# A change to a kernel

A Trainium2 kernel in Tile for eight cores. Each change is traced through the code before it is run; then its result is given, and at the end why.

## The inputs

From the reference program:

~~~python
kernel_name = 'mk_seq_preln_d1_jaxref_r4_b9e82a'
~~~

The reference program's inputs, by name, type and shape, before any split over the cores:

~~~text
L0_attn_qz: bfloat16 [4, 1024, 256]
L0_attn_ternary_factor_u: bfloat16 [1024, 256]
L0_attn_ternary_factor_v: bfloat16 [1024, 256]
L0_ffn_wq: bfloat16 [256, 256]
L0_ffn_wk: bfloat16 [256, 256]
L0_ffn_wv: bfloat16 [256, 256]
L0_ffn_wo: bfloat16 [256, 256]
L0_ffn_w1: bfloat16 [256, 1024]
L0_ffn_w2: bfloat16 [1024, 256]
L0_ffn_w3: bfloat16 [256, 1024]
L0_ffn_attn_norm_w: bfloat16 [256]
L0_ffn_ff_norm_w: bfloat16 [256]
L0_ffn_moe_norm_w: bfloat16 [256]
L0_ffn_router_w: bfloat16 [256, 8]
L0_ffn_ew1: bfloat16 [8, 256, 256]
L0_ffn_ew2: bfloat16 [8, 256, 256]
L0_ffn_ew3: bfloat16 [8, 256, 256]
~~~

## The kernel

This version passes the check below.

~~~python
import ml_dtypes
import numpy as np
import concourse.bass as bass
from concourse import mybir
from concourse.replica_groups import get_cc_xor_peer_info
BF = mybir.dt.bfloat16
F32 = mybir.dt.float32
ACTF = mybir.ActivationFunctionType
OP = mybir.AluOpType
AX = mybir.AxisListType
EPS = 1e-5
NEG = -30000.0
SAFE = (75.0 / (0.25 * 256.0 * 1.03)) ** 2
def input_shard_spec():
    return {
        "L0_attn_qz": (("core_a", "core_b"), None, None),
        "L0_attn_ternary_factor_u": ("hbm", None),
        "L0_attn_ternary_factor_v": ("hbm", None),
    }
def _tables():
    kc = np.zeros((128, 1024), np.float32)
    qc = np.zeros((2, 128, 512), np.float32)
    for i in range(4):
        kc[32 * i + 16, :] = 1.0
        for j in range(4):
            kc[32 * i + 17 + j, 512 + 128 * j : 512 + 128 * (j + 1)] = 1.0
            qc[0, 32 * i + 17 + j, 128 * j : 128 * (j + 1)] = NEG
    mask = np.where(np.arange(128)[None, :] > np.arange(128)[:, None], NEG, 0.0)
    b16 = ml_dtypes.bfloat16
    return kc, qc.astype(b16), mask.astype(b16)
def kernel(tc, ins, outs):
    nc = tc.nc
    out = outs[0]
    x = ins["L0_attn_qz"]
    kc_np, qc_np, mask_np = _tables()
    kc_d = nc.inline_tensor(kc_np[:, 512:1024].astype(ml_dtypes.bfloat16), name="kconst")
    kb_d = nc.inline_tensor(np.ascontiguousarray(kc_np[:, 0:1]), name="kbias")
    qc_d = nc.inline_tensor(qc_np, name="qconst")
    mk_d = nc.inline_tensor(mask_np, name="cmask")
    bones_np = np.kron(np.eye(4), np.ones((32, 32))).astype(np.float32)
    bo_d = nc.inline_tensor(bones_np, name="blockones")
    id_d = nc.inline_tensor(np.eye(128, dtype=np.float32), name="identf32")
    from contextlib import ExitStack
    with ExitStack() as es:
        sb = es.enter_context(tc.sbuf_pool(name="sb", bufs=1))
        wk = es.enter_context(tc.sbuf_pool(name="wk", bufs=4))
        ps_ctx = tc.psum_pool(name="ps", bufs=1)
        ps = ps_ctx.__enter__()
        def psF():
            return ps.tile([128, 1024], F32, name="F", tag="F", bufs=3)
        def psT():
            return ps.tile([128, 8, 128], BF, name="T", tag="F", bufs=3)
        def psT_f32():
            return ps.tile([128, 512], F32, name="Tf", tag="F", bufs=3)
        def psA():
            return ps.tile([128, 512], F32, name="A", tag="A", bufs=1)
        def psB():
            return ps.tile([128, 512], F32, name="B", tag="B", bufs=1)
        half = nc.sync.partition_id() % 2
        xl = sb.tile([128, 8, 256], BF, name="xl")
        xv = x[0].rearrange("(j two p) d -> two p j d", two=2, p=128)
        uf = sb.tile([128, 4, 256], BF, name="uf")
        vf = sb.tile([128, 4, 256], BF, name="vf")
        halfa = nc.scalar.partition_id() % 2
        nc.sync.dma_start(out=xl[:, 0:4, :], in_=xv[bass.ds(half, 1)].rearrange("o p j d -> (o p) j d"))
        xd = nc.scalar.dma_start(out=xl[:, 4:8, :], in_=xv[bass.ds(1 - halfa, 1)].rearrange("o p j d -> (o p) j d"))
        nc.sync.dma_start(out=uf[:], in_=ins["L0_attn_ternary_factor_u"].rearrange("(m p) d -> p m d", p=128))
        nc.scalar.dma_start(out=vf[:], in_=ins["L0_attn_ternary_factor_v"].rearrange("(m p) d -> p m d", p=128))
        recv = sb.tile([128, 8, 256], BF, name="recv")
        gath = sb.tile([128, 7, 4, 256], BF, name="gath")
        ident = sb.tile([128, 128], BF, name="ident")
        nc.vector.memset(ident[:], 0.0)
        nc.gpsimd.affine_select(out=ident[:], in_=ident[:], pattern=[[-1, 128]], compare_op=OP.not_equal,
                                fill=1.0, base=0, channel_multiplier=1)
        tri = sb.tile([128, 128], BF, name="tri")
        nc.gpsimd.memset(tri[:], 3.0e38)
        nc.gpsimd.affine_select(out=tri[:], in_=tri[:], pattern=[[1, 128]], compare_op=OP.is_ge, fill=0.0,
                                base=0, channel_multiplier=-1)
        mhalf = sb.tile([128, 4], F32, name="mhalf")
        nc.vector.memset(mhalf[:], -0.5)
        def rsqrt(o, i, scale, n):
            nc.gpsimd.tensor_scalar(o, i, scale, EPS, OP.mult, OP.add)
            nc.gpsimd.tensor_tensor(o, o, mhalf[:, 0:n], OP.pow)
        def ln_stats(src, mv):
            st = wk.tile([128, 6], F32, name="bn")
            nc.vector.bn_stats(out=st[:], in_=src)
            nc.vector.bn_aggr(out=mv, in_=st[:])
        def busy(n, out, lhsT, rhs):
            for _ in range(n):
                nc.tensor.matmul(out, lhsT=lhsT, rhs=rhs, start=True, stop=True)
        fTt = sb.tile([128, 2, 2, 512], BF, name="fTt", tag="r12")
        fT = {"u": fTt[:, 0, :, :], "v": fTt[:, 1, :, :]}
        z = sb.tile([128, 8, 256], BF, name="z", tag="r4")
        mv1 = sb.tile([128, 8, 2], F32, name="mv1")
        rs1 = sb.tile([128, 8], F32, name="rs1")
        nm1 = sb.tile([128, 8], F32, name="nm1")
        zT = sb.tile([128, 2, 1024], BF, name="zT", tag="r5")
        table = sb.tile([128, 1], F32, name="table")
        every = {mybir.EngineType.PE, mybir.EngineType.Activation, mybir.EngineType.DVE, mybir.EngineType.Pool}
        with tc.manual_schedule(engines=every):
            nc.scalar.activation(table[:], mhalf[:, 0:1], ACTF.Sigmoid)
            Fw = psF()
            busy(38, Fw[:, 0:128], ident[:], ident[:])
            for nm, src in (("u", uf), ("v", vf)):
                tp = psT()
                for k in range(2):
                    for m in range(4):
                        nc.tensor.transpose(tp[:, 4 * k + m, :], src[:, m, k * 128 : (k + 1) * 128], ident[:])
                nc.scalar.copy(out=fT[nm], in_=tp[:].rearrange("p (k m) s -> p k (m s)", k=2))
            for hh in range(2):
                sl = slice(4 * hh, 4 * hh + 4)
                for i in range(4 * hh, 4 * hh + 4):
                    ln_stats(xl[:, i, :], mv1[:, i, :])
                rsqrt(rs1[:, sl], mv1[:, sl, 1], 1.0, 4)
            Fw = psF()
            busy(14, Fw[:, 0:128], ident[:], ident[:])
            tps = []
            for hh in range(2):
                sl = slice(4 * hh, 4 * hh + 4)
                nc.vector.scalar_tensor_tensor(out=nm1[:, sl], in0=mv1[:, sl, 0], scalar=-1.0, in1=rs1[:, sl],
                                               op0=OP.mult, op1=OP.mult)
                tp = psT()
                tps.append(tp)
                for i in range(4):
                    t = 4 * hh + i
                    if i % 2:
                        nc.scalar.activation(z[:, t, :], xl[:, t, :], ACTF.Identity, bias=nm1[:, t : t + 1],
                                             scale=rs1[:, t : t + 1])
                    else:
                        nc.vector.tensor_scalar(z[:, t, :], xl[:, t, :], mv1[:, t, 0:1], rs1[:, t : t + 1],
                                                OP.subtract, OP.mult)
                for i in range(4):
                    t = 4 * hh + i
                    for k in range(2):
                        nc.tensor.transpose(tp[:, 4 * k + i, :], z[:, t, k * 128 : (k + 1) * 128], ident[:])
            for hh in range(2):
                nc.vector.tensor_copy(zT[:, :, hh * 512 : (hh + 1) * 512],
                                      tps[hh][:].rearrange("p (k i) s -> p k (i s)", k=2))
        def late(ins_):
            tc.add_manual_dep(ins_.ins, xd.ins.name,
                              mybir.DependencyInfo(mybir.DependencyClass.Sync, mybir.DependencyReason.DATA),
                              reason="weights after the tokens")
        def wload(name, k, n, t=None):
            if t is None:
                t = sb.tile([128, k, n], BF, name="w_" + name)
            late(nc.sync.dma_start(out=t[:, :, :], in_=ins["L0_ffn_" + name].rearrange("(k p) n -> p k n", p=128)))
            return t
        wqk = sb.tile([128, 2, 2, 256], BF, name="wqk", tag="r14")
        wq_r = wload("wq", 2, 256, wqk[:, 0, :, :])
        wk_r = wload("wk", 2, 256, wqk[:, 1, :, :])
        wv = wload("wv", 2, 256)
        rw = wload("router_w", 2, 8)
        kc = sb.tile([128, 512], BF, name="kc")
        late(nc.sync.dma_start(out=kc[:], in_=kc_d[:]))
        kb = sb.tile([128, 1], F32, name="kb")
        late(nc.sync.dma_start(out=kb[:], in_=kb_d[:]))
        qc = sb.tile([128, 512], BF, name="qc")
        late(nc.sync.dma_start(out=qc[:], in_=qc_d[bass.ds(half, 1)].rearrange("o p q -> (o p) q")))
        cmask = sb.tile([128, 128], BF, name="cmask")
        late(nc.sync.dma_start(out=cmask[:], in_=mk_d[:]))
        bones = sb.tile([128, 128], F32, name="bones")
        late(nc.sync.dma_start(out=bones[:], in_=bo_d[:]))
        identf = sb.tile([128, 128], F32, name="identf")
        late(nc.sync.dma_start(out=identf[:], in_=id_d[:]))
        wop = sb.tile([128, 4, 256], BF, name="wop")
        nc.gpsimd.memset(wop[:], 0.0)
        wo_v = ins["L0_ffn_wo"].rearrange("(g i d) n -> i d g n", g=4, i=4)
        for i in range(4):
            late(nc.sync.dma_start(out=wop[32 * i : 32 * i + 16, :, :], in_=wo_v[i]))
        nw = {}
        for nm in ("attn_norm_w", "ff_norm_w", "moe_norm_w"):
            t = sb.tile([128, 256], BF, name=nm)
            late(nc.sync.dma_start(out=t[:], in_=ins["L0_ffn_" + nm][:].partition_broadcast(128)))
            nw[nm] = t
        wqp = sb.tile([128, 2, 16, 32], BF, name="wqp")
        wkp = sb.tile([128, 2, 16, 32], BF, name="wkp")
        nc.gpsimd.memset(wqp[:], 0.0)
        nc.gpsimd.memset(wkp[:], 0.0)
        nc.gpsimd.tensor_copy(wqp[:, :, :, 0:16], wq_r.rearrange("p k (h d) -> p k h d", d=16))
        nc.gpsimd.tensor_copy(wkp[:, :, :, 0:16], wk_r.rearrange("p k (h d) -> p k h d", d=16))
        cnt = [0]
        def evict(o, i):
            cnt[0] += 1
            if cnt[0] % 2:
                nc.vector.tensor_copy(o, i)
            else:
                nc.scalar.copy(out=o, in_=i)
        UT = sb.tile([128, 4, 1024], BF, name="UT", tag="r1")
        VT = sb.tile([128, 4, 1024], BF, name="VT", tag="r2")
        Ut = sb.tile([128, 4, 8, 128], BF, name="Ut", tag="r3")
        Vt = sb.tile([128, 4, 8, 128], BF, name="Vt", tag="r9")
        def proj(dst, nm, hp, eng):
            F = psF()
            for n in range(2):
                for k in range(2):
                    nc.tensor.matmul(F[:, n * 512 : (n + 1) * 512], lhsT=fT[nm][:, k, hp * 128 : (hp + 1) * 128],
                                     rhs=zT[:, k, n * 512 : (n + 1) * 512], start=(k == 0), stop=(k == 1))
            if eng == "a":
                nc.scalar.copy(out=dst[:, hp, :], in_=F[:])
            else:
                nc.vector.tensor_copy(dst[:, hp, :], F[:])
        def projN(dst, nm, hp):
            F = psF()
            for t in range(8):
                for k in range(2):
                    nc.tensor.matmul(F[:, t * 128 : (t + 1) * 128], lhsT=zT[:, k, t * 128 : (t + 1) * 128],
                                     rhs=fT[nm][:, k, hp * 128 : (hp + 1) * 128], start=(k == 0), stop=(k == 1))
            nc.vector.tensor_copy(dst[:, hp, :, :].rearrange("p t r -> p (t r)"), F[:])
        def natT(dst, src, hp):
            nc.sync.dma_start_transpose(out=dst[:, hp, :, :], in_=src[:, hp, :])
        v1T = sb.tile([128, 4, 1024], BF, name="v1T", tag="r7")
        v2T = sb.tile([128, 4, 1024], BF, name="v2T", tag="r8")
        part1 = sb.tile([128, 1024], F32, name="part1", tag="r6")
        pairs = []
        for hp in range(4):
            for ti, th in enumerate((1, 0)):
                order = (0, 2, 4, 6) if ti == 0 else (4, 6, 0, 2)
                for pos, st in enumerate(order):
                    pairs.append((hp, th, st, ti, pos))
        live, sgT, acc, quad = {}, {}, {}, {}
        DIRECT = (6, 13, 20, 27, len(pairs) - 1)
        def do_F(p, j):
            hp, th, st, ti, pos = pairs[p]
            F = psF()
            for a in range(2):
                nc.tensor.matmul(F[:, a * 512 : (a + 1) * 512],
                                 lhsT=UT[a * 64 : (a + 1) * 64, hp, (st + j) * 128 : (st + j + 1) * 128],
                                 rhs=VT[a * 64 : (a + 1) * 64, hp, th * 512 : (th + 1) * 512],
                                 start=True, stop=True)
            if j == 0:
                if p % 2 == 0:
                    quad[0] = sb.tile([128, 2, 2, 2, 512], BF, name="sg", tag="e%d" % (p // 2 % 3))
                live[p] = quad[0][:, p % 2]
            sg = live[p]
            nc.scalar.activation(sg[:, j].rearrange("p a t -> p (a t)"), F[:], ACTF.Sigmoid, scale=1.0 / 1024.0)
            if j == 1 and p not in DIRECT:
                t = wk.tile([128, 2, 2, 4, 128], BF, name="sgT", tag="sgT", bufs=5)
                nc.sync.dma_start_transpose(out=t[:].rearrange("p u a c s -> p (u a c) s"),
                                            in_=sg.rearrange("p u a t -> p (u a t)"))
                sgT[p] = lambda a, tt: t[:, :, a, tt, :]
        def do_FT(p, j):
            hp, th, st, ti, pos = pairs[p]
            F = psF()
            for c in range(2):
                tt = 2 * j + c
                for a in range(2):
                    nc.tensor.matmul(F[:, a * 512 + c * 256 : a * 512 + (c + 1) * 256],
                                     lhsT=VT[a * 64 : (a + 1) * 64, hp, (th * 4 + tt) * 128 : (th * 4 + tt + 1) * 128],
                                     rhs=UT[a * 64 : (a + 1) * 64, hp, st * 128 : (st + 2) * 128],
                                     start=True, stop=True)
            if j == 0:
                t = wk.tile([128, 2, 2, 512], BF, name="sgD", tag="sgT", bufs=5)
                sgT[p] = lambda a, tt: t[:, tt // 2, a, (tt % 2) * 256 : (tt % 2) * 256 + 256]
                sgT[p, 0] = t
            nc.scalar.activation(sgT[p, 0][:, j, :, :].rearrange("p a n -> p (a n)"), F[:], ACTF.Sigmoid,
                                 scale=1.0 / 1024.0)
        def do_v2(p):
            hp, th, st, ti, pos = pairs[p]
            if pos == 0:
                acc["v2"] = psA()
            A = acc["v2"]
            for j in range(2):
                for a in range(2):
                    nc.tensor.matmul(A[a * 64 : (a + 1) * 64, :], lhsT=Ut[:, hp, st + j, a * 64 : a * 64 + 64],
                                     rhs=live[p][:, j, a, :], start=(pos == 0 and j == 0), stop=(pos == 3 and j == 1))
            if pos == 3:
                nc.vector.tensor_copy(v2T[:, hp, th * 512 : (th + 1) * 512], A[:])
        def do_v1(p):
            hp, th, st, ti, pos = pairs[p]
            if pos % 2 == 0:
                acc["v1"] = psB()
            B = acc["v1"]
            c = (pos % 2) * 256
            for tt in range(4):
                for a in range(2):
                    nc.tensor.matmul(B[a * 64 : (a + 1) * 64, c : c + 256],
                                     lhsT=Vt[:, hp, th * 4 + tt, a * 64 : a * 64 + 64],
                                     rhs=sgT[p](a, tt), start=(tt == 0), stop=(tt == 3))
            if pos % 2:
                c0 = (st // 4) * 512
                if ti == 0:
                    nc.vector.tensor_copy(part1[:, c0 : c0 + 512], B[:])
                else:
                    nc.vector.tensor_tensor(v1T[:, hp, c0 : c0 + 512], B[:], part1[:, c0 : c0 + 512], OP.add)
        Gs = sb.tile([128, 8, 256], BF, name="Gs", tag="r10")
        xg = sb.tile([128, 8, 256], F32, name="xg", tag="r11")
        xr = xg
        x2 = sb.tile([128, 8, 256], F32, name="x2", tag="r1")
        def do_G(t0):
            G = ps.tile([128, 2, 256], F32, name="G", tag="F", bufs=3)
            for i in range(2):
                n = 0
                for src, fac in ((v1T, uf), (v2T, vf)):
                    for hp in range(4):
                        nc.tensor.matmul(G[:, i, :], lhsT=src[:, hp, (t0 + i) * 128 : (t0 + i + 1) * 128],
                                         rhs=fac[:, hp, :], start=(n == 0), stop=(n == 7))
                        n += 1
            sl = slice(t0, t0 + 2)
            nc.scalar.activation(Gs[:, sl, :], G[:], ACTF.Copy, scale=1.0 / 1024.0)
            dst, addend = (x2, xr) if t0 < 4 else (xg, xl)
            nc.vector.scalar_tensor_tensor(out=dst[:, sl, :], in0=G[:], scalar=1.0 / 1024.0, in1=addend[:, sl, :],
                                           op0=OP.mult, op1=OP.add)
        def send(src_q):
            for arm in tc.SwitchCoreId([mybir.EngineType.Pool]):
                pr = get_cc_xor_peer_info(arm.logical, 1, node_id_4=arm.node_id_4)
                cc.remote_dma(recv[:, 4 * (1 - src_q) : 4 * (1 - src_q) + 4, :], Gs[:, 4 * src_q : 4 * src_q + 4, :],
                              remote_sem=cc.sems[src_q], pid=pr.peer_pid, routing_id=pr.peer_routing_id,
                              dma_engine_mask=pr.peer_dma_mask)
        flag = sb.tile([128, 1], mybir.dt.int32, name="flag")
        gsum = sb.tile([128, 4], F32, name="gsum")
        gmx = sb.tile([128, 1], F32, name="gmx")
        def bound(st):
            if st < 2:
                for g in (2 * st, 2 * st + 1):
                    gq = psT_f32()
                    for w, wt in enumerate((wqp, wkp)):
                        for k in range(2):
                            wg = wt[:, k, 4 * g : 4 * g + 4, :].rearrange("p h d -> p (h d)")
                            nc.tensor.matmul(gq[:, w * 128 : (w + 1) * 128], lhsT=wg, rhs=wg, start=(k == 0),
                                             stop=(k == 1))
                    gm = wk.tile([128, 128], F32, name="gm", tag="gm", bufs=2)
                    nc.vector.tensor_tensor(gm[:], gq[:, 0:128], bones[:], OP.mult)
                    nc.vector.tensor_tensor(gm[:], gm[:], gq[:, 128:256], OP.mult)
                    nc.vector.tensor_reduce(gsum[:, g : g + 1], gm[:], AX.X, OP.add)
            elif st == 2:
                gq = psT_f32()
                nc.tensor.matmul(gq[:, 0:4], lhsT=bones[:], rhs=gsum[:], start=True, stop=True)
                nc.vector.tensor_reduce(gmx[:], gq[:, 0:4], AX.X, OP.max)
            else:
                gq = psT_f32()
                nc.tensor.matmul(gq[0:1, 0:128], lhsT=gmx[:], rhs=identf[:], start=True, stop=True)
                nc.vector.tensor_reduce(gmx[0:1, :], gq[0:1, 0:128], AX.X, OP.max)
                nc.vector.tensor_scalar(gmx[0:1, :], gmx[0:1, :], SAFE, None, OP.is_le)
                nc.vector.tensor_scalar(flag[0:1, :], gmx[0:1, :], -1.0, 1.0, OP.mult, OP.add)
        LAG = 4
        NP = len(pairs)
        extra = {}
        for hp in range(1, 4):
            b0 = 8 * (hp - 1)
            extra[b0 + 2] = lambda hp=hp: proj(UT, "u", hp, "v")
            extra[b0 + 3] = lambda hp=hp: proj(VT, "v", hp, "v")
            if hp == 2:
                extra[b0 + 5] = lambda hp=hp: natT(Ut, UT, hp)
            else:
                extra[b0 + 5] = lambda hp=hp: projN(Ut, "u", hp)
            extra[b0 + 6] = lambda hp=hp: natT(Vt, VT, hp)
        for st, p in enumerate((25, 26, 27, 28)):
            extra[p] = lambda st=st: bound(st)
        with tc.manual_schedule(engines={mybir.EngineType.PE, mybir.EngineType.SP}):
            proj(UT, "u", 0, "v")
            proj(VT, "v", 0, "a")
            for p in range(NP + LAG):
                if p in DIRECT:
                    do_F(p, 0)
                    do_F(p, 1)
                    do_FT(p, 0)
                    do_FT(p, 1)
                elif p < NP:
                    do_F(p, 0)
                    do_F(p, 1)
                if p == 0:
                    projN(Ut, "u", 0)
                if p == 1:
                    projN(Vt, "v", 0)
                if p in extra:
                    extra[p]()
                if p == NP - 1:
                    warm = sb.tile([128, 1], BF, name="warm")
                    nc.scalar.activation(warm[:], live[p][:, 1, 1, 511:512], ACTF.Exp)
                if 1 <= p <= NP:
                    do_v2(p - 1)
                if p >= LAG:
                    do_v1(p - LAG)
                if p == NP - 3 + LAG:
                    do_G(4)
                if p == NP - 2 + LAG:
                    do_G(6)
        ew = {}
        for n, nm in enumerate(("ew1", "ew3", "ew2")):
            t = sb.tile([128, 8, 2, 256], BF, name=nm, tag="e%d" % n)
            for e4 in range(2):
                nc.sync.dma_start(out=t[:, 4 * e4 : 4 * e4 + 4], in_=ins["L0_ffn_" + nm][4 * e4 : 4 * e4 + 4].rearrange(
                    "e (k p) n -> p e k n", p=128))
            ew[nm] = t
        w1 = wload("w1", 2, 1024)
        w3 = wload("w3", 2, 1024)
        w2 = wload("w2", 8, 256)
        cc = es.enter_context(
            tc.collective(replica_groups=[list(range(8))], shared_outs=[recv[:], gath[:]], sems=5)
        )
        unsafe = nc.values_load(flag[0:1, 0:1], engines=[mybir.EngineType.PE, mybir.EngineType.DVE],
                                min_val=0, max_val=1)
        send(1)
        cc.wait_inc(cc.sems[1], 16, acquire=[recv[:, 0:4, :]])
        z2 = sb.tile([128, 8, 256], BF, name="z2", tag="r4")
        z2f = sb.tile([128, 4, 256], F32, name="z2f", tag="r6")
        z2l = sb.tile([128, 4, 256], BF, name="z2l", tag="r13")
        mv2 = sb.tile([128, 8, 2], F32, name="mv2")
        rs2 = sb.tile([128, 8], F32, name="rs2")
        nm2 = sb.tile([128, 8], F32, name="nm2")
        xz = sb.tile([128, 4, 256], F32, name="xz", tag="r7")
        def ln2_stats(t0):
            sl = slice(t0, t0 + 2)
            for t in (t0, t0 + 1):
                ln_stats(x2[:, t, :], mv2[:, t, :])
            rsqrt(rs2[:, sl], mv2[:, sl, 1], 1.0, 2)
        def ln2_x(t0):
            sl = slice(t0, t0 + 2)
            nc.vector.tensor_tensor(x2[:, sl, :], xg[:, sl, :], recv[:, sl, :], OP.add)
        def ln2_z(t0, act):
            sl = slice(t0, t0 + 2)
            if act:
                nc.vector.scalar_tensor_tensor(out=nm2[:, sl], in0=mv2[:, sl, 0], scalar=-1.0, in1=rs2[:, sl],
                                               op0=OP.mult, op1=OP.mult)
            for t in (t0, t0 + 1):
                if act:
                    nc.scalar.activation(z2[:, t, :], x2[:, t, :], ACTF.Identity, bias=nm2[:, t : t + 1],
                                         scale=rs2[:, t : t + 1])
                else:
                    nc.vector.tensor_scalar(z2[:, t, :], x2[:, t, :], mv2[:, t, 0:1], rs2[:, t : t + 1],
                                            OP.subtract, OP.mult)
        every = {mybir.EngineType.PE, mybir.EngineType.DVE, mybir.EngineType.Activation, mybir.EngineType.Pool}
        with tc.manual_schedule(engines=every):
            for i in range(2):
                nc.vector.tensor_tensor(xr[:, 2 * i : 2 * i + 2, :], xl[:, 2 * i : 2 * i + 2, :],
                                        recv[:, 2 * i : 2 * i + 2, :], OP.add)
            do_G(0)
            ln2_stats(0)
            do_G(2)
        send(0)
        cc.wait_inc(cc.sems[0], 16, acquire=[recv[:, 4:8, :]])
        ps_ctx.__exit__(None, None, None)
        ps = es.enter_context(tc.psum_pool(name="ps2", bufs=1, reuse_waits="tile"))
        def psS():
            return ps.tile([128, 2, 512], F32, name="S", tag="S", bufs=2)
        hn = [0]
        def tagH():
            hn[0] += 1
            return "H%d" % (hn[0] % 2)
        def psH(tag=None):
            return ps.tile([128, 512], F32, name="H", tag=tag or tagH(), bufs=1)
        def psT():
            return ps.tile([128, 8, 128], BF, name="T", tag=tagH(), bufs=1)
        def psA():
            return ps.tile([128, 512], F32, name="A", tag="A", bufs=1)
        def psB():
            return ps.tile([128, 512], F32, name="B", tag="B", bufs=1)
        z2T = sb.tile([128, 2, 1024], BF, name="z2T", tag="r5")
        z2lT = sb.tile([128, 2, 512], BF, name="z2lT", tag="r14")
        KT = sb.tile([128, 4, 1024], BF, name="KT", tag="r2")
        QT = sb.tile([128, 4, 512], BF, name="QT", tag="r12")
        vp = sb.tile([128, 8, 16, 32], BF, name="vp", tag="r9")
        nc.gpsimd.memset(vp[:], 1.0)
        def ln2_T(t0, eng):
            tp = psT()
            for i in range(2):
                for k in range(2):
                    nc.tensor.transpose(tp[:, 2 * k + i, :], z2[:, t0 + i, k * 128 : (k + 1) * 128], ident[:])
            o, i_ = z2T[:, :, t0 * 128 : (t0 + 2) * 128], tp[:, 0:4, :].rearrange("p (k i) s -> p k (i s)", k=2)
            if eng:
                nc.scalar.copy(out=o, in_=i_)
            else:
                nc.vector.tensor_copy(o, i_)
        def ln2_f(t0):
            sl = slice(t0, t0 + 2)
            nc.vector.scalar_tensor_tensor(out=nm2[:, sl], in0=mv2[:, sl, 0], scalar=-1.0, in1=rs2[:, sl],
                                           op0=OP.mult, op1=OP.mult)
            for t in (t0, t0 + 1):
                nc.scalar.activation(z2f[:, t, :], x2[:, t, :], ACTF.Identity, bias=nm2[:, t : t + 1],
                                     scale=rs2[:, t : t + 1])
        def ln2_low():
            for t in range(4):
                nc.gpsimd.tensor_tensor(z2l[:, t, :], z2f[:, t, :], z2[:, t, :], OP.subtract)
            for t in range(4):
                nc.gpsimd.tensor_tensor(xz[:, t, :], x2[:, t, :], z2f[:, t, :], OP.add)
        def heads(wt, hh, g2, put):
            F = psS()
            for n in range(2):
                g = 2 * g2 + n
                for k in range(2):
                    nc.tensor.matmul(F[:, n, :], lhsT=wt[:, k, 4 * g : 4 * g + 4, :].rearrange("p h d -> p (h d)"),
                                     rhs=z2T[:, k, hh * 512 : (hh + 1) * 512], start=(k == 0), stop=(k == 1))
            put(slice(2 * g2, 2 * g2 + 2), F)
        def put_q(gs, F):
            nc.vector.tensor_tensor(QT[:, gs, :], F[:], qc[:].unsqueeze(1).to_broadcast([128, 2, 512]), OP.add)
        def put_k0(gs, F):
            nc.scalar.activation(KT[:, gs, 0:512], F[:], ACTF.Identity, bias=kb[:])
        def put_k1(gs, F):
            nc.vector.tensor_tensor(KT[:, gs, 512:1024], F[:], kc[:].unsqueeze(1).to_broadcast([128, 2, 512]), OP.add)
        def vproj(t0):
            F = psS()
            for i in range(4):
                for k in range(2):
                    nc.tensor.matmul(F[:, i // 2, (i % 2) * 256 : (i % 2) * 256 + 256],
                                     lhsT=z2T[:, k, (t0 + i) * 128 : (t0 + i + 1) * 128],
                                     rhs=wv[:, k, :], start=(k == 0), stop=(k == 1))
            nc.scalar.copy(out=vp[:, t0 : t0 + 4, :, 0:16], in_=F[:].rearrange("p b (i h d) -> p (b i) h d", i=2, d=16))
        def lowT():
            tp = psT()
            for k in range(2):
                for i in range(4):
                    nc.tensor.transpose(tp[:, 4 * k + i, :], z2l[:, i, k * 128 : (k + 1) * 128], ident[:])
            nc.vector.tensor_copy(z2lT[:], tp[:].rearrange("p (k i) s -> p k (i s)", k=2))
        gbc = sb.tile([128, 8, 512], BF, name="gbc", tag="r8")
        gateb = sb.tile([128, 4, 8], BF, name="gateb")
        def router():
            lg = psH()
            for i in range(4):
                n = 0
                for src in (z2T, z2lT):
                    for k in range(2):
                        nc.tensor.matmul(lg[:, i * 8 : (i + 1) * 8], lhsT=src[:, k, i * 128 : (i + 1) * 128], rhs=rw[:, k, :],
                                         start=(n == 0), stop=(n == 3))
                        n += 1
            lgv = lg[:, 0:32].rearrange("p (i e) -> p i e", e=8)
            lmax = sb.tile([128, 4], F32, name="lmax")
            nc.vector.tensor_reduce(lmax[:], lgv, AX.X, OP.max)
            ev = sb.tile([128, 4, 8], F32, name="ev")
            nc.vector.tensor_tensor(ev[:], lgv, lmax[:].unsqueeze(2).to_broadcast([128, 4, 8]), OP.subtract)
            nc.scalar.activation(ev[:], ev[:], ACTF.Exp)
            esum = sb.tile([128, 4], F32, name="esum")
            nc.vector.tensor_reduce(esum[:], ev[:], AX.X, OP.add)
            nc.vector.reciprocal(esum[:], esum[:])
            top = sb.tile([128, 4, 8], F32, name="top")
            rep = sb.tile([128, 4, 8], F32, name="rep")
            for i in range(4):
                nc.vector.max(out=top[:, i, :], in_=ev[:, i, :])
            nc.vector.memset(top[:, :, 2:8], -5.0)
            for i in range(4):
                nc.vector.match_replace(out=rep[:, i, :], in_to_replace=top[:, i, :], in_values=ev[:, i, :], imm_value=0.0)
            gate = sb.tile([128, 4, 8], F32, name="gate")
            nc.vector.tensor_tensor(gate[:], ev[:], rep[:], OP.subtract)
            nc.vector.tensor_tensor(gateb[:], gate[:], esum[:].unsqueeze(2).to_broadcast([128, 4, 8]), OP.mult)
        def gates():
            for q in range(4):
                gp = psS()
                for u in range(2):
                    e = 2 * q + u
                    for i in range(4):
                        nc.tensor.matmul(gp[:, u, i * 128 : (i + 1) * 128],
                                         lhsT=gateb[:, i, e : e + 1].to_broadcast([128, 128]),
                                         rhs=ident[:], start=True, stop=True)
                if q % 2:
                    nc.vector.tensor_scalar(gbc[:, 2 * q : 2 * q + 2, :], gp[:], 0.5, None, OP.mult)
                else:
                    nc.scalar.activation(gbc[:, 2 * q : 2 * q + 2, :], gp[:], ACTF.Copy, scale=0.5)
        def row_maxima():
            mx = wk.tile([128, 4, 2, 16], F32, name="mx", tag="mx", bufs=1)
            mpad = wk.tile([128, 16, 32], BF, name="mpad", tag="mpad", bufs=1)
            nc.vector.memset(mpad[:], 0.0)
            for j in range(4):
                n = (j + 1) * 128
                for h in range(16):
                    g, i = h // 4, h % 4
                    for w in range(2):
                        F = psH()
                        nc.tensor.matmul(F[:, 0:n], lhsT=QT[32 * i : 32 * i + 32, g, j * 128 : (j + 1) * 128],
                                         rhs=KT[32 * i : 32 * i + 32, g, w * 512 : w * 512 + n],
                                         start=True, stop=True, tile_position=(32 * i, 0))
                        if w == 0:
                            nc.tensor.matmul(F[:, j * 128 : n], lhsT=ident[:], rhs=cmask[:], start=False, stop=True,
                                             skip_group_check=True)
                        nc.vector.tensor_reduce(mx[:, j, w, h : h + 1], F[:, 0:n], AX.X, OP.max)
                nc.vector.tensor_tensor(mx[:, j, 0, :], mx[:, j, 0, :], mx[:, j, 1, :], OP.max)
                nc.vector.tensor_scalar(mpad[:, :, 16], mx[:, j, 0, :], -1.0, None, OP.mult)
                tp = psT()
                for g in range(4):
                    nc.tensor.transpose(tp[:, g, :], mpad[:, 4 * g : 4 * g + 4, :].rearrange("p h d -> p (h d)"), ident[:])
                nc.vector.tensor_tensor(QT[:, :, j * 128 : (j + 1) * 128], QT[:, :, j * 128 : (j + 1) * 128],
                                        tp[:, 0:4, :], OP.add)
        oT = sb.tile([128, 4, 512], BF, name="oT", tag="r10")
        pvs, Ps = {}, {}
        def att_S(st, pairwise=False):
            F = [psS() for _ in range(2)]
            rows = ((0, 1), (2, 3)) if pairwise else ((0, 1, 2, 3),)
            for w, (g, j, q0, n, off, _, _), i4 in (
                [(w, b, i4) for i4 in rows for w in range(2) for b in st]
            ):
                if True:
                    kt = 4 * w + j
                    for i in i4:
                        nc.tensor.matmul(F[i // 2][:, i % 2, w * 256 + off : w * 256 + off + n],
                                         lhsT=KT[32 * i : 32 * i + 32, g, kt * 128 : (kt + 1) * 128],
                                         rhs=QT[32 * i : 32 * i + 32, g, q0 : q0 + n],
                                         start=True, stop=True, tile_position=(32 * i, 0))
            P = wk.tile([128, 4, 2, 256], BF, name="P", tag="sgT", bufs=5)
            for i in range(2):
                nc.scalar.activation(P[:, 2 * i : 2 * i + 2, :, :].rearrange("p i w n -> p (i w n)"),
                                     F[i][:].rearrange("p i n -> p (i n)"), ACTF.Exp, scale=0.25)
            Ps[st] = P
        def att_mask(st):
            P = Ps[st]
            offs = [off for g, j, q0, n, off, _, _ in st if q0 == 128 * j]
            if len(offs) == 2:
                v = P[:, :, 0, :].rearrange("p i (o n) -> p i o n", o=2)
                nc.vector.tensor_tensor(v, v, tri[:].unsqueeze(1).unsqueeze(1).to_broadcast([128, 4, 2, 128]), OP.min)
            elif offs:
                v = P[:, :, 0, offs[0] : offs[0] + 128]
                nc.vector.tensor_tensor(v, v, tri[:].unsqueeze(1).to_broadcast([128, 4, 128]), OP.min)
        def att_PV(st):
            P = Ps.pop(st)
            for g, j, q0, n, off, acc, col in st:
                new = acc not in pvs
                if new:
                    pvs[acc] = psB() if acc == "0b" else psA()
                for w in (1, 0):
                    kt = 4 * w + j
                    for i in range(4):
                        nc.tensor.matmul(pvs[acc][32 * i : 32 * i + 32, col : col + n], lhsT=vp[:, kt, 4 * g + i, :],
                                         rhs=P[:, i, w, off : off + n], start=(new and w == 1), stop=True,
                                         tile_position=(0, 32 * i), skip_group_check=True)
        pTs = {}
        def norm_a(acc, width):
            pT = wk.tile([128, 16, 32], F32, name="pT", tag="pT", bufs=2)
            nc.vector.transpose(pT[:, 0 : width // 32, :].rearrange("p c r -> p (c r)"), pvs[acc][:, 0:width])
            pTs[acc] = pT
        def norm_b(acc, parts):
            n = parts[-1][2] + parts[-1][3]
            pT = pTs.pop(acc)[:, 0 : n // 32, :]
            rc = wk.tile([128, 16], F32, name="rc", tag="rc", bufs=2)
            nc.vector.reciprocal(rc[:, 0 : n // 32], pT[:, :, 16])
            oN = wk.tile([128, 16, 32], BF, name="oN", tag="oN", bufs=2)
            nc.vector.tensor_tensor(oN[:, 0 : n // 32, :], pT,
                                    rc[:, 0 : n // 32].unsqueeze(2).to_broadcast([128, n // 32, 32]), OP.mult)
            oNf = oN[:].rearrange("p c r -> p (c r)")
            for g, q0, c, w in parts:
                nc.vector.transpose(oT[:, g, q0 : q0 + w], oNf[:, c : c + w])
        def rms_scale(src, pre=1.0):
            junk = wk.tile([128, 256], BF, name="junk", tag="junk", bufs=2)
            ss = wk.tile([128, 1], F32, name="ss", tag="ss", bufs=4)
            nc.scalar.activation(junk[:], src, ACTF.Square, scale=pre, accum_out=ss[:])
            rs = wk.tile([128, 1], F32, name="rs", tag="rs", bufs=4)
            rsqrt(rs[:], ss[:], 1.0 / 256.0, 1)
            return rs
        def mm_glu(H, wt, rhs, nm):
            n = 512 // nm
            for m in range(nm):
                for k in range(2):
                    nc.tensor.matmul(H[:, m * n : (m + 1) * n], lhsT=wt(k, m), rhs=rhs(k), start=(k == 0), stop=(k == 1))
        def glu_a(H, wa, rhs, nm):
            mm_glu(H, wa, rhs, nm)
            n = 512 // nm
            th_ = wk.tile([128, nm, n], BF, name="th_", tag="th_", bufs=2)
            nc.scalar.activation(th_[:].rearrange("p m n -> p (m n)"), H, ACTF.Tanh, scale=0.5)
            am = wk.tile([128, nm, n], BF, name="am", tag="am", bufs=2)
            nc.vector.scalar_tensor_tensor(out=am[:], in0=th_[:], scalar=1.0,
                                           in1=H.rearrange("p (m n) -> p m n", m=nm), op0=OP.add, op1=OP.mult)
            return am
        def glu_b(H, wb, rhs, dst, nm, am):
            mm_glu(H, wb, rhs, nm)
            nc.vector.tensor_tensor(dst, am[:], H.rearrange("p (m n) -> p m n", m=nm), OP.mult)
        base = sb.tile([128, 4, 256], F32, name="base", tag="r11")
        hb = sb.tile([128, 4, 256], BF, name="hb", tag="r13")
        hT = sb.tile([128, 2, 512], BF, name="hT", tag="r14")
        fg = sb.tile([128, 8, 512], BF, name="fg", tag="r3")
        ob = sb.tile([128, 4, 256], BF, name="ob")
        ams, g2s, mos, mss = {}, {}, {}, {}
        def exp_a(hf, e):
            q0 = 256 * hf
            ams[hf, e] = glu_a(psH("H0")[:], lambda k, m: ew["ew1"][:, e, k, m * 128 : (m + 1) * 128],
                               lambda k: z2T[:, k, q0 : q0 + 256], 2)
        def exp_b(hf, e):
            q0 = 256 * hf
            gg = wk.tile([128, 2, 256], BF, name="gg", tag="gg", bufs=3)
            glu_b(psH("H1")[:], lambda k, m: ew["ew3"][:, e, k, m * 128 : (m + 1) * 128],
                  lambda k: z2T[:, k, q0 : q0 + 256], gg[:], 2, ams.pop((hf, e)))
            g2 = wk.tile([128, 2, 256], BF, name="g2", tag="g2", bufs=3)
            nc.gpsimd.tensor_tensor(g2[:], gg[:], gbc[:, e : e + 1, q0 : q0 + 256].to_broadcast([128, 2, 256]), OP.mult)
            g2s[hf, e] = g2
        def exp_O(hf, e):
            if e == 0:
                mos[0] = psB()
            mo, g2 = mos[0], g2s.pop((hf, e))
            for m in range(2):
                for i in range(2):
                    nc.tensor.matmul(mo[:, i * 256 : (i + 1) * 256], lhsT=g2[:, m, i * 128 : (i + 1) * 128],
                                     rhs=ew["ew2"][:, e, m, :], start=(e == 0 and m == 0 and i == 0),
                                     stop=(e == 7 and m == 1), skip_group_check=True)
        def moe_copy(hf):
            ms = wk.tile([128, 2, 256], F32, name="ms", tag="ms", bufs=1)
            nc.vector.tensor_copy(ms[:].rearrange("p i n -> p (i n)"), mos[0][:])
            mss[hf] = ms
        def moe_ss(hf):
            mss[hf, "rs"] = [rms_scale(mss[hf][:, i, :]) for i in range(2)]
        def moe_out(hf):
            for i in range(2):
                t = 2 * hf + i
                nc.vector.scalar_tensor_tensor(out=base[:, t, :], in0=mss[hf][:, i, :], scalar=mss[hf, "rs"][i][:],
                                               in1=nw["moe_norm_w"][:], op0=OP.mult, op1=OP.mult)
                nc.gpsimd.tensor_tensor(base[:, t, :], base[:, t, :], xz[:, t, :], OP.add)
        def dense_a(t):
            ao = psH()[:, 0:256]
            for g in range(4):
                nc.tensor.matmul(ao, lhsT=oT[:, g, t * 128 : (t + 1) * 128], rhs=wop[:, g, :],
                                 start=(g == 0), stop=(g == 3))
            rs = rms_scale(ao)
            tm = wk.tile([128, 256], F32, name="tm", tag="tm", bufs=2)
            nc.vector.tensor_tensor(tm[:], ao, nw["attn_norm_w"][:], OP.mult)
            nc.vector.scalar_tensor_tensor(out=hb[:, t, :], in0=tm[:], scalar=rs[:], in1=z2f[:, t, :],
                                           op0=OP.mult, op1=OP.add)
            nc.vector.scalar_tensor_tensor(out=base[:, t, :], in0=tm[:], scalar=rs[:], in1=base[:, t, :],
                                           op0=OP.mult, op1=OP.add)
        def dense_t(t):
            tp = psT()
            for k in range(2):
                nc.tensor.transpose(tp[:, k, :], hb[:, t, k * 128 : (k + 1) * 128], ident[:])
            nc.vector.tensor_copy(hT[:, :, t * 128 : (t + 1) * 128], tp[:, 0:2, :])
        def dense_h(t, u, wide=False):
            c0 = 4 * u * 128
            H = psS() if wide else None
            H = (H[:, 0, :], H[:, 1, :]) if wide else (psH("H0")[:], psH("H1")[:])
            am = glu_a(H[0], lambda k, m: w1[:, k, c0 + m * 128 : c0 + (m + 1) * 128],
                       lambda k: hT[:, k, t * 128 : (t + 1) * 128], 4)
            glu_b(H[1], lambda k, m: w3[:, k, c0 + m * 128 : c0 + (m + 1) * 128],
                  lambda k: hT[:, k, t * 128 : (t + 1) * 128], fg[:, 4 * u : 4 * u + 4, t * 128 : (t + 1) * 128], 4, am)
        def dense_o(t):
            fo = psH()[:, 0:256]
            for m in range(8):
                nc.tensor.matmul(fo, lhsT=fg[:, m, t * 128 : (t + 1) * 128], rhs=w2[:, m, :],
                                 start=(m == 0), stop=(m == 7))
            rs = rms_scale(fo, 0.5)
            tm = wk.tile([128, 256], F32, name="tm", tag="tm", bufs=2)
            nc.vector.tensor_tensor(tm[:], fo, ffh[:], OP.mult)
            nc.vector.scalar_tensor_tensor(out=ob[:, t, :], in0=tm[:], scalar=rs[:], in1=base[:, t, :],
                                           op0=OP.mult, op1=OP.add)
        ffh = sb.tile([128, 256], F32, name="ffh")
        nc.gpsimd.tensor_scalar(ffh[:], nw["ff_norm_w"][:], 0.5, None, OP.mult)
        ov = out.rearrange("b (j two p) d -> b two p j d", two=2, p=128)
        def gather(hf, a, b, q):
            sl = slice(2 * hf + a, 2 * hf + b)
            sem = cc.sems[2 + q]
            for arm in tc.SwitchCoreId([mybir.EngineType.Pool]):
                r = arm.logical % 8
                if r:
                    pr = get_cc_xor_peer_info(arm.logical, r, node_id_4=arm.node_id_4)
                    cc.remote_dma(gath[:, r - 1, sl, :], ob[:, sl, :], remote_sem=sem, pid=pr.peer_pid,
                                  routing_id=pr.peer_routing_id, dma_engine_mask=pr.peer_dma_mask)
                else:
                    n = sum(get_cc_xor_peer_info(arm.logical, q, node_id_4=arm.node_id_4).peer_dma_mask.bit_count()
                            for q in range(1, 8))
                    cc.wait_inc(sem, n, acquire=[gath[:, :, sl, :]])
        ex = [(hf, e) for hf in (1, 0) for e in range(8)]
        every = {mybir.EngineType.PE, mybir.EngineType.DVE, mybir.EngineType.Activation, mybir.EngineType.Pool}
        with tc.manual_schedule(engines=every):
            Fw = psS()
            busy(14, Fw[:, 0, :], ident[:], wv[:].rearrange("p k n -> p (k n)"))
            ln2_z(0, False)
            ln2_T(0, True)
            ln2_f(0)
            ln2_stats(2)
            ln2_x(4)
            ln2_z(2, False)
            ln2_T(2, True)
            ln2_f(2)
            ln2_stats(4)
            ln2_x(6)
            ln2_stats(6)
            ln2_low()
            ln2_z(4, True)
            heads(wqp, 0, 0, put_q)
            heads(wkp, 0, 0, put_k0)
            ln2_z(6, True)
            heads(wqp, 0, 1, put_q)
            heads(wkp, 0, 1, put_k0)
            lowT()
            ln2_T(4, False)
            ln2_T(6, False)
            vproj(0)
            router()
            heads(wkp, 1, 0, put_k1)
            heads(wkp, 1, 1, put_k1)
            vproj(4)
            gates()
        with tc.If(unsafe):
            row_maxima()
        steps, ends = [], {}
        for gp in range(2):
            for u in range(2):
                for j in range(3):
                    steps.append(((2 * gp + u, j, 256, 256, 0, "3%d" % gp, 256 * u),))
            steps.append(tuple((2 * gp + u, 3, 384, 128, 128 * u, "3%d" % gp, 256 * u + 128) for u in range(2)))
            ends[len(steps) - 1] = ("3%d" % gp, 512, [(2 * gp + u, 256, 256 * u, 256) for u in range(2)])
        for g in range(4):
            steps.append(tuple((g, j, 128, 128, 128 * j, "1", 128 * g) for j in range(2)))
        ends[len(steps) - 1] = ("1", 512, [(g, 128, 128 * g, 128) for g in range(4)])
        for gp in range(2):
            acc = "0" + "ab"[gp]
            steps.append(tuple((2 * gp + u, 0, 0, 128, 128 * u, acc, 128 * u) for u in range(2)))
            ends[len(steps) - 1] = (acc, 256, [(2 * gp + u, 0, 128 * u, 128) for u in range(2)])
        NS = len(steps)
        mid = {n: [] for n in range(NS + 1)}
        post = {n: [] for n in range(NS + 1)}
        for u in range(16):
            mid[u + 2].append(lambda u=u: exp_O(*ex[u]))
        for hf, u in ((1, 7), (0, 15)):
            post[u + 2].append(lambda hf=hf: moe_copy(hf))
            post[u + 3].append(lambda hf=hf: moe_ss(hf))
            post[u + 4].append(lambda hf=hf: moe_out(hf))
        mid[16] += [lambda: dense_a(2), lambda: dense_a(3)]
        mid[17] += [lambda: dense_t(2), lambda: dense_t(3), lambda: dense_h(2, 0)]
        mid[18] += [lambda: dense_h(2, 1), lambda: dense_h(3, 0)]
        mid[19] += [lambda: dense_h(3, 1), lambda: dense_o(2)]
        pe = {mybir.EngineType.PE}
        nb = [None]
        def att(rng):
            for n in rng:
                if n < 16:
                    exp_a(*ex[n])
                if nb[0]:
                    norm_b(nb[0][0], nb[0][2])
                    nb[0] = None
                if n < NS:
                    att_S(steps[n], n >= 16)
                for f in mid[n]:
                    f()
                if n:
                    att_PV(steps[n - 1])
                if n < 16:
                    exp_b(*ex[n])
                if n - 1 in ends:
                    nb[0] = ends[n - 1]
                    norm_a(nb[0][0], nb[0][1])
                if n < NS:
                    att_mask(steps[n])
                for f in post[n]:
                    f()
        att(range(NS + 1))
        if True:
            norm_b(nb[0][0], nb[0][2])
            dense_a(1)
            dense_o(3)
            dense_a(0)
            dense_t(1)
            dense_h(1, 0)
        gather(1, 0, 2, 0)
        if True:
            dense_h(1, 1, True)
            dense_t(0)
            dense_h(0, 0)
            dense_h(0, 1, True)
            dense_o(1)
        gather(0, 1, 2, 1)
        if True:
            dense_o(0)
        gather(0, 0, 1, 2)
        is0 = nc.sync.partition_id() == 0
        with tc.If(is0):
            for sl in (slice(2, 4), slice(1, 2), slice(0, 1)):
                nc.sync.dma_start(out=ov[0, 0][:, sl, :], in_=ob[:, sl, :])
                for r in range(1, 8):
                    nc.sync.dma_start(out=ov[r // 2, r % 2][:, sl, :], in_=gath[:, r - 1, sl, :])
~~~

## The check

Each version is built for the chip and then run in the instruction-level simulator with its race detector on. The run must end, and the outputs must be finite and agree with the reference within bounds. A version can fail by a data race, a semaphore race, a deadlock, NaN or inf, wrong values, a read of memory that it has not written, or a refusal by the build. The simulator fills memory that was never written with NaN and refuses most reads of bytes that still belong to an earlier tile. Tile gives a tile its slot at its first write; tiles of one tag take their slots in the order in which the code first writes them, while other ready work may be reordered; a deadlock over slots is found when the kernel is built. The race detector takes semaphore waits and drains, with what follows from them, as order. Queue order serves between TensorE's matmuls and transposes, except in the row-tile case below; on another engine it does not order a compute instruction's write after an earlier compute instruction's read, whatever the distance. It also counts as data races, when nothing orders them, two engines on one PSUM bank and 32-partition quadrant, reads included; two matmuls from different row tiles of one tiling mode into one bank and quadrant; and two Pool instructions in which different Q7 cores both read or both write the same 16 partitions, the cores being counted from each operand's start partition. A wait on an engine's compute instruction covers its earlier compute instructions. Most reads of SBUF or PSUM bytes last written under another tensor's name are refused, padding included.

## Change 1, to the kernel above

~~~diff
--- before.py
+++ after.py
@@ -468,9 +468,10 @@
             for t in (t0, t0 + 1):
                 nc.scalar.activation(z2f[:, t, :], x2[:, t, :], ACTF.Identity, bias=nm2[:, t : t + 1],
                                      scale=rs2[:, t : t + 1])
-        def ln2_low():
-            for t in range(4):
+        def ln2_low(t0):
+            for t in (t0, t0 + 1):
                 nc.gpsimd.tensor_tensor(z2l[:, t, :], z2f[:, t, :], z2[:, t, :], OP.subtract)
+        def ln2_xz():
             for t in range(4):
                 nc.gpsimd.tensor_tensor(xz[:, t, :], x2[:, t, :], z2f[:, t, :], OP.add)
         def heads(wt, hh, g2, put):
@@ -752,10 +753,12 @@
             ln2_z(2, False)
             ln2_T(2, True)
             ln2_f(2)
+            ln2_low(0)
             ln2_stats(4)
             ln2_x(6)
+            ln2_low(2)
             ln2_stats(6)
-            ln2_low()
+            ln2_xz()
             ln2_z(4, True)
             heads(wqp, 0, 0, put_q)
             heads(wkp, 0, 0, put_k0)
@@ -766,11 +769,10 @@
             ln2_T(4, False)
             ln2_T(6, False)
             vproj(0)
+            vproj(4)
             router()
             heads(wkp, 1, 0, put_k1)
             heads(wkp, 1, 1, put_k1)
-            vproj(4)
-            gates()
         with tc.If(unsafe):
             row_maxima()
         steps, ends = [], {}
@@ -824,7 +826,9 @@
                     att_mask(steps[n])
                 for f in post[n]:
                     f()
-        att(range(NS + 1))
+        att(range(1))
+        gates()
+        att(range(1, NS + 1))
         if True:
             norm_b(nb[0][0], nb[0][2])
             dense_a(1)
~~~

### Trace

1. The hunks, in order.
 - `ln2_low(t0)` now subtracts two tiles per call into z2l (tag r13). `ln2_xz()` takes over the four adds into xz (tag r7). All are Pool, SBUF.
 - The call sites: `ln2_low(0)` goes after `ln2_f(2)`, `ln2_low(2)` after `ln2_x(6)`, `ln2_xz()` after `ln2_stats(6)`.
 - `vproj(4)` moves ahead of `router()` (PSUM tag S, vp tiles 4..7). `gates()` leaves the manual block.
 - `att(range(NS + 1))` is split into `att(range(1))`, `gates()`, `att(range(1, NS + 1))`. This touches gbc (tag r8), gateb and PSUM tag S.

2. Are the operands of the split `ln2_low` written before use? `ln2_low(0)` reads z2f tiles 0,1 and z2 tiles 0,1. z2 comes from `ln2_z(0, False)` on VectorE and z2f from `ln2_f(0)` on ScalarE, both traced earlier. `ln2_low(2)` reads tiles 2,3, written by `ln2_z(2, False)` and `ln2_f(2)`, also earlier. The two calls cover tiles 0,1 and 2,3, the same four as before. `lowT()` reads z2l tiles 0..3 later. Closed by the position of `lowT()`.

3. Can the new Pool order cause a cycle? Pool is in `every`, so it follows code order: `ln2_low(0)`, rsqrt for tiles 4,5, `ln2_low(2)`, rsqrt for 6,7, `ln2_xz`. `ln2_low(0)` waits for ScalarE's `ln2_f(0)`, which needs rs2 of tiles 0,1 from the earlier `ln2_stats(0)`. `ln2_low(2)` needs `ln2_f(2)`, hence rs2 of tiles 2,3 from `ln2_stats(2)`. No ScalarE or VectorE work feeding these waits on a later Pool result: `ln2_z(4, True)` waits on rs2 for 4,5, but it is traced after everything `ln2_low(2)` consumes. No cycle.

4. Could Pool cores meet without order in the new neighbours? The rsqrt operands, z2l, z2f, z2, x2 and xz all begin at partition 0 and span 128 partitions. Core k therefore keeps partitions 16k..16k+15 in each instruction; the Trainium skill's GPSIMD page gives that ownership. Different cores never share a 16-partition group here. Closed.

5. Tag order for z2l and xz. r13 holds z2l, then hb, whose first write is in `dense_a(2)` at n=16. r7 holds v1T and then xz. v1T's last readers are the `do_G` matmuls, all traced before. The split changes neither order.

6. Does the earlier `vproj(4)` have its inputs? It reads `z2T[:, k, (t0 + i) * 128 ...]` with t0=4, that is columns 512..1023. `ln2_T(4, False)` and `ln2_T(6, False)` write columns 512:768 and 768:1024 and stand before `vproj(0)`. Its psS tile takes the next of two S slots. F is evicted by `nc.scalar.copy` before any further tile needs that slot, and `router()` uses H tags, so it holds none. vp's other users, `att_PV`, come later. Closed.

7. `gates()` writes gbc in four trips, q=0..3, with experts 2q and 2q+1 per trip: `nc.scalar.activation(gbc[:, 2 * q : 2 * q + 2, :], ...)` for even q and `nc.vector.tensor_scalar(gbc[:, 2 * q ...` for odd q. These are the only writes to gbc in the kernel. No memset of it stands anywhere; the `sb.tile(..., name="gbc", tag="r8")` call writes nothing.

8. Who reads gbc, and when first? The sole reader is `exp_b`: `nc.gpsimd.tensor_tensor(g2[:], gg[:], gbc[:, e : e + 1, q0 : q0 + 256]...)`. Does `att(range(1))` reach it? For n=0 the loop body runs:
 - `if n < 16: exp_a(*ex[n])`: taken.
 - `nb[0]` is None: no norm_b.
 - `att_S(steps[0])`: taken.
 - `mid[0]` is empty, since exp_O starts at `mid[u + 2]`, so index 2.
 - `if n: att_PV(...)`: skipped.
 - `if n < 16: exp_b(*ex[n])`: taken.
 The first entry of ex, built `for hf in (1, 0) for e in range(8)`, is (1, 0). So e=0 and q0=256, and the multiply reads `gbc[:, 0:1, 256:512]`.

9. Is any write of gbc traced before that? The manual block no longer calls `gates()`. `row_maxima()` touches QT, mx, mpad and PSUM only. `att_S` and `exp_a` write P, th_ and am. So the read in `exp_b(1, 0)` is traced before the first gbc write, in `gates()` q=0. Dependencies follow traced order: the q=0 activation becomes a write after that read, not a producer for it. A scheduler free to reorder ready work cannot put the write first without breaking that dependency.

10. What do those bytes hold? Tag r8 was v2T, [128, 4, 1024] BF = 8192 bytes per partition. gbc is [128, 8, 512] BF, also 8192 bytes. v2T was filled by `do_v2` and read last by `do_G`. With bufs=1 for pool sb, gbc's place is v2T's slot. At the read, the bytes at offset 512 to 1023 of the slot were last written under the name v2T, which the check refuses. A tile given its slot only at first write has no valid contents earlier either way.

11. Remaining trips: n=1..15 read gbc after `gates()`, experts 1..7 and then 0..7 with q0=0, all covered. Only the n=0 trip is misplaced. For PSUM, `att_S(steps[0])` takes two S tiles, both evicted by the Exp activations inside it. The four gate tiles can then rotate through the S slots, with evictions on ScalarE and VectorE. No slot cycle appears.

12. Weighing: the Pool split and the earlier `vproj(4)` close. The `gates()` move leaves the first expert's gate multiply ahead of every write of the gbc bytes it reads, on every schedule. The forecast is a refused read of a tile not yet written, whose slot still carries v2T's data. Had the read been allowed, the wrong gate for expert 0 in rows 256..511 would give wrong values, but that lies behind the refusal. A build-time rejection of an access to an unplaced tile is a lesser possibility.

Verdict before the run: it reads memory that it has not written, or goes out of bounds (chance of passing: 2 in 100).

### Result

The version read memory that it had not written, or went out of bounds.

~~~text
concourse.bass_interp.WorkerFailure: Worker process crashed during simulation: 1 (exit code 1), 2 (exit code 1), 3 (exit code 1), 4 (exit code 1), 5 (exit code 1), 6 (exit code 1), 7 (exit code 1), 8 (exit code 1)
Worker 1 raised RuntimeError: Attempt to read data for sbuf tensor gbc_2478 (id: 130) accessed memory that's potentially conflicting with
- v2T_311 (line 212, id: 49)
(The other workers' errors are in this exception's `raised`, and on stderr.)
~~~

## Trying a fix

Steps 8 to 10 found it: the message's gbc_2478 is read by the first `exp_b` while v2T_311 still owns those bytes of tag r8. A repair must put `gates()` before that read; `mid[0]` does so and still keeps it behind the first scores.

~~~diff
--- before.py
+++ after.py
@@ -827,7 +827,6 @@
                 for f in post[n]:
                     f()
-        att(range(1))
-        gates()
-        att(range(1, NS + 1))
+        mid[0].append(gates)
+        att(range(NS + 1))
         if True:
             norm_b(nb[0][0], nb[0][2])
~~~

With n=0 the body now runs `exp_a`, `att_S`, the four gate trips and only then `exp_b`, so every gbc byte has a traced writer before its first reader. The four gate tiles take the S slots after the two score tiles, whose Exp reads already stand in `att_S`. The H tiles are not involved. What remains is an order fault from the moved `vproj(4)` or the split Pool work that the refusal hid; neither shows one. Chance of passing: 92 in 100.

The patched version passed the check.

The run confirms the patched version in the simulator; it was not run on a chip. The patch cures the fault: every `gbc` byte read is now written first. The gates still follow the first step's scores outside the manual block, but their code now stands ahead of the first `exp_b` and `att_mask`. Putting `gates()` directly before the attention loop would also supply the order. No run tested the Pool split or the moved `vproj(4)` alone.

## Why change 1 failed

The deciding rule comes from the check's statement: most reads of SBUF or PSUM bytes last written under another tensor's name are refused. Before the change, `gates()` closed the manual block, so all four writing trips stood ahead of every `exp_b`.

By the code a chip would be harmed too: the first gate multiply, expert 0 for columns 256..511, would take `v2T` data as gate values and feed wrong products into `exp_O`. Not run on a chip.

The trace in hindsight. Steps 7 to 10 decided it: sole writer, sole reader, the n=0 trip reaching `exp_b`, and the shared slot. Step 10's byte range holds when recounted: columns 256 to 511 of expert 0 in bfloat16 are bytes 512 to 1023.

Step 9 is false in one detail: `row_maxima()` does not touch "QT, mx, mpad and PSUM only", since it also reads `KT`, `cmask` and `ident`. The step also leaves out the PSUM tiles that `att_S` and `exp_a` write. None of the three writes `gbc`, so the step's conclusion stands. Step 6 is too wide where it says that `vp`'s other users come later: `nc.gpsimd.memset(vp[:], 1.0)` and `vproj(0)` stand before `vproj(4)`. The change leaves both ahead of it, so nothing turns on this.

The result settles step 12's doubt between a refusal by the build and one by the simulator: the workers crashed during simulation. The Pool split and the earlier `vproj(4)` also stand in the patched version, which passed.

To carry over. When a block that fills a buffer is moved into or past a software-pipelined loop, run the loop's first trip by hand and check that each buffer it reads has its writer traced earlier, above all where the buffer shares a tag with an older tile.
